# A change to a kernel

A Trainium2 kernel in Tile for eight cores. Each change is traced through the code before it is run; then its result is given, and at the end why.

## The inputs

The reference program's inputs, by name, type and shape, before any split over the cores:

~~~text
x: bfloat16 [16, 128, 96, 96]
L0_conv_ln1_w: bfloat16 [128]
L0_conv_ln1_b: bfloat16 [128]
L0_conv_wq: bfloat16 [128, 128]
L0_conv_wk: bfloat16 [128, 128]
L0_conv_wv: bfloat16 [128, 128]
L0_conv_wp: bfloat16 [128, 128]
L0_conv_ln2_w: bfloat16 [128]
L0_conv_ln2_b: bfloat16 [128]
L0_conv_w_in: bfloat16 [512, 128, 1, 1]
L0_conv_w_dw: bfloat16 [512, 1, 3, 3]
L0_conv_w_out: bfloat16 [128, 512, 1, 1]
~~~

## The kernel

This version passes the check below.

~~~python
import concourse.bass as bass
import concourse.tile as tile
from concourse import mybir
from concourse.libnrt import PhysicalAddress, logical_to_physical_core_id
from concourse.kernels.custom_comms.operand import get_peer_info
F32 = mybir.dt.float32
BF = mybir.dt.bfloat16
H16 = mybir.dt.float16
I32 = mybir.dt.int32
ALU = mybir.AluOpType
ACTF = mybir.ActivationFunctionType
ENG = mybir.EngineType
AX = mybir.AxisListType
C, H, W = 128, 96, 96
NT = H * W
IMGS = 2
NCH = 6
CR = H // NCH
CT = CR * W
HT = 384
TT = CT // 128
NB = 4
VW = 100
EPS = 1e-5
P = "L0_conv_"
def input_shard_spec():
    return {"x": (("core_a", "core_b", "hbm"), None, None, None)}
def kernel(tc, ins, outs):
    nc = tc.nc
    x, out = ins["x"], outs[0]
    V, S, G, PE, SP = nc.vector, nc.scalar, nc.gpsimd, nc.tensor, nc.sync
    NK = IMGS * NCH
    chunks = [(i, k) for i in range(IMGS) for k in range(NCH)]
    recv = nc.dram_tensor("recv", [NK, 7, 128, CT], BF)
    import contextlib
    with contextlib.ExitStack() as ctx:
        const = ctx.enter_context(tc.tile_pool(name="const", bufs=1))
        work = ctx.enter_context(tc.tile_pool(name="work", bufs=2))
        psum = ctx.enter_context(tc.tile_pool(name="psum", bufs=2, space=bass.MemoryType.PSUM))
        turn = [0]
        def pair(dt=F32):
            w = 512 if dt == F32 else 1024
            turn[0] += 1
            return psum.tile([128, 2, w], dt, name="pair", tag=f"pair{turn[0] % 3}", bufs=1)
        def one(dt=F32):
            w = 512 if dt == F32 else 1024
            return psum.tile([128, w], dt, name="one", tag="one", bufs=1)
        xs = [const.tile([128, NT], BF, name=f"x{i}") for i in range(IMGS)]
        def load_x(n):
            i, k = chunks[n]
            xi = x[i].rearrange("c h w -> c (h w)")
            SP.dma_start(out=xs[i][:, k * CT:(k + 1) * CT], in_=xi[:, k * CT:(k + 1) * CT])
        wqkv = const.tile([128, 4, 128], BF, name="wqkv")
        w_in = work.tile([128, NB, 128], BF, name="w_in", tag="fe", bufs=1)
        w_dw = const.tile([128, NB, 3, 3], BF, name="w_dw")
        w_out = work.tile([128, 512], BF, name="w_out", tag="X", bufs=1)
        lnp_b = const.tile([128, 4], BF, name="lnp_b")
        load_x(0)
        load_x(1)
        SP.dma_start(out=w_in[:], in_=ins[P + "w_in"].rearrange("(b o) i p q -> o b (i p q)", b=NB))
        SP.dma_start(out=w_dw[:], in_=ins[P + "w_dw"].rearrange("(b o) i y z -> o b (i y) z", b=NB))
        load_x(2)
        for n, key in enumerate(("ln1_w", "ln1_b", "ln2_w", "ln2_b")):
            SP.dma_start(out=lnp_b[:, n:n + 1], in_=ins[P + key].rearrange("(c o) -> c o", o=1))
        load_x(3)
        for n, key in enumerate(("wq", "wk", "wv", "wp")):
            SP.dma_start(out=wqkv[:, n, :], in_=ins[P + key][:, :])
        load_x(4)
        SP.dma_start(out=w_out[:], in_=ins[P + "w_out"].rearrange("o i p q -> o (i p q)"))
        for n in range(5, NK):
            load_x(n)
        ident = const.tile([128, 128], BF, name="ident")
        identf = const.tile([128, 128], F32, name="identf")
        identh = const.tile([128, 128], H16, name="identh")
        G.memset(identf[:], 0.0)
        G.affine_select(out=identf[:], in_=identf[:], compare_op=ALU.not_equal, fill=1.0, base=0,
                        pattern=[[-1, 128]], channel_multiplier=1)
        cmat = const.tile([128, 128], BF, name="cmat")
        V.tensor_scalar(out=cmat[:], in0=identf[:], scalar1=-1.0 / 128, scalar2=None, op0=ALU.add)
        V.tensor_copy(out=ident[:], in_=identf[:])
        V.tensor_copy(out=identh[:], in_=identf[:])
        onesd = const.tile([128, 1], BF, name="onesd")
        V.memset(onesd[:], 1.0 / 128)
        onesf = const.tile([128, 1], F32, name="onesf")
        V.memset(onesf[:], 1.0)
        nhalf = const.tile([128, TT], F32, name="nhalf")
        G.memset(nhalf[:], -0.5)
        mask = const.tile([128, 8, 16], F32, name="mask")
        G.memset(mask[:], 0.0)
        G.affine_select(out=mask[:], in_=mask[:], compare_op=ALU.is_ge, fill=-1e30, base=0,
                        pattern=[[-16, 8], [0, 16]], channel_multiplier=1)
        G.affine_select(out=mask[:], in_=mask[:], compare_op=ALU.is_ge, fill=-1e30, base=15,
                        pattern=[[16, 8], [0, 16]], channel_multiplier=-1)
        lnp = const.tile([128, 4], F32, name="lnp")
        ln1w, ln1b, ln2w, ln2b = (lnp[:, n:n + 1] for n in range(4))
        st_ = {}
        def ln_center(key, src, p):
            if p == 0:
                st_[key] = [work.tile([128, CT], BF, name="xc", bufs=3)]
            xc = st_[key][0]
            ps = pair()
            for h in range(2):
                o = (2 * p + h) * HT
                PE.matmul(ps[:, h, 0:HT], lhsT=cmat[:], rhs=src[:, o:o + HT], start=True, stop=True)
            S.copy(xc[:, 2 * p * HT:2 * (p + 1) * HT].rearrange("c (h t) -> c h t", h=2), ps[:, :, 0:HT])
        def ln_square(key, first):
            xc = st_[key][0]
            sq = work.tile([128, CT], BF, name="sq", bufs=2)
            if first:
                V.tensor_tensor(out=sq[:], in0=xc[:], in1=xc[:], op=ALU.mult)
            else:
                S.activation(sq[:], xc[:], ACTF.Square)
            st_[key].append(sq)
        def ln_rstd(key, first):
            xc, sq = st_[key]
            vp = one()
            for j in range(TT):
                PE.matmul(vp[:, j:j + 1], lhsT=sq[:, j * 128:(j + 1) * 128], rhs=onesd[:], start=True, stop=True)
            ve = work.tile([128, TT], F32, name="ve", bufs=3)
            V.tensor_scalar(out=ve[:], in0=vp[:, 0:TT], scalar1=EPS, scalar2=None, op0=ALU.add)
            r = work.tile([128, TT], F32, name="r", bufs=3)
            if first:
                S.activation(r[:], ve[:], ACTF.Sqrt)
                V.reciprocal(ve[:], r[:])
                r = ve
            else:
                G.tensor_tensor(out=r[:], in0=ve[:], in1=nhalf[:], op=ALU.pow)
            R = work.tile([128, TT, 128], BF, name="R", bufs=2)
            G.tensor_copy(out=R[:], in_=r[:].unsqueeze(2).to_broadcast([128, TT, 128]))
            st_[key] = [xc, R]
        def ln_apply(key, dst, p):
            xc, R = st_.pop(key) if p else st_[key]
            ps = pair()
            for h in range(2):
                for t in range(3):
                    PE.matmul(ps[:, h, t * 128:(t + 1) * 128], lhsT=R[:, (2 * p + h) * 3 + t, :],
                              rhs=ident[:], start=True, stop=True)
            sl = slice(2 * p * HT, 2 * (p + 1) * HT)
            V.tensor_tensor(out=dst[:, sl].rearrange("c (h t) -> c h t", h=2),
                            in0=xc[:, sl].rearrange("c (h t) -> c h t", h=2),
                            in1=ps[:, :, 0:HT], op=ALU.mult)
        zb = [const.tile([128, H + 2, W], BF, name=f"z{i}") for i in range(IMGS)]
        for i in range(IMGS):
            G.memset(zb[i][:, 0, :], 0.0)
            G.memset(zb[i][:, H + 1, :], 0.0)
        def zrows(i, k):
            return zb[i][:, 1 + k * CR:1 + (k + 1) * CR, :].rearrange("c h w -> c (h w)")
        def xcols(i, k):
            return xs[i][:, k * CT:(k + 1) * CT]
        XW = 132
        gps, xTs = {}, {}
        def p1_a(n):
            for p in range(2):
                ln_center(n, xcols(*chunks[n]), p)
        def p1_sq(n):
            ln_square(n, True)
        def p1_b(n):
            ln_rstd(n, True)
        def p1_c0(n):
            ln_apply(n, zrows(*chunks[n]), 0)
        def p1_c1(n):
            ln_apply(n, zrows(*chunks[n]), 1)
        def p1_d(n):
            zz = zrows(*chunks[n])
            ps = pair(BF)
            for j in range(TT):
                PE.transpose(ps[:, j // 6, (j % 6) * 128:(j % 6 + 1) * 128], zz[:, j * 128:(j + 1) * 128], ident[:])
            xT = xTs[n] = work.tile([128, TT, XW], BF, name="xT", tag="Sm", bufs=3)
            V.memset(xT[:, :, 128:129], 1.0)
            S.copy(xT[:, :, 0:128].rearrange("p (a b) c -> p a b c", a=2),
                   ps[:, :, 0:768].rearrange("p a (b c) -> p a b c", c=128))
        def p1_e(n):
            i, k = chunks[n]
            xT = xTs.pop(n)
            if k == 0:
                gps[i] = psum.tile([128, 512], F32, name="gram", tag="gram", bufs=1)
            for j in range(TT):
                PE.matmul(gps[i][:, 0:129], lhsT=xT[:, j, 0:128], rhs=xT[:, j, 0:129],
                          start=k == 0 and j == 0, stop=k == NCH - 1 and j == TT - 1)
        aw = {}
        def attn_weights():
            V.tensor_copy(out=lnp[:], in_=lnp_b[:])
            tp = pair(BF)
            for n in range(4):
                PE.transpose(tp[:, 0, n * 128:(n + 1) * 128], wqkv[:, n, :], ident[:])
            wT = work.tile([128, 2, 128], F32, name="wqkT", tag="pr", bufs=1)
            V.tensor_copy(out=wT[:], in_=tp[:, 0, 0:256].rearrange("p (a b) -> p a b", a=2))
            wpT = const.tile([128, 128], F32, name="wpT")
            V.tensor_copy(out=wpT[:], in_=tp[:, 0, 384:512])
            wvf = const.tile([128, 128], F32, name="wvf")
            V.tensor_copy(out=wvf[:], in_=wqkv[:, 2, :])
            aT = const.tile([128, 256], F32, name="aT")
            V.tensor_scalar(out=aT[:], in0=wT[:].rearrange("p a b -> p (a b)"), scalar1=ln1w, scalar2=None, op0=ALU.mult)
            bp = one()
            PE.matmul(bp[0:1, 0:256], lhsT=ln1b, rhs=wT[:].rearrange("p a b -> p (a b)"), start=True, stop=True)
            brow = const.tile([1, 256], F32, name="brow")
            V.tensor_copy(out=brow[:], in_=bp[0:1, 0:256])
            aw.update(wpT=wpT, wvf=wvf, aT=aT, brow=brow)
        mts = {}
        def attention(i):
            aT, brow, wpT, wvf = (aw[n] for n in ("aT", "brow", "wpT", "wvf"))
            gs = work.tile([128, 129], F32, name="gs", bufs=1)
            V.tensor_copy(out=gs[:], in_=gps[i][:, 0:129])
            ps = one()
            PE.matmul(ps[0:1, 0:128], lhsT=gs[:, 128:129], rhs=identf[:], start=True, stop=True)
            srow = work.tile([1, 128], F32, name="srow", bufs=1)
            V.tensor_copy(out=srow[:], in_=ps[0:1, 0:128])
            yield
            ps = one()
            PE.matmul(ps[:, 0:256], lhsT=gs[:, 0:128], rhs=aT[:], start=True, stop=False)
            PE.matmul(ps[:, 0:256], lhsT=srow[:], rhs=brow[:], start=False, stop=True)
            qk = work.tile([128, 256], F32, name="qk", bufs=1)
            V.tensor_copy(out=qk[:], in_=ps[:, 0:256])
            yield
            ps = one()
            PE.matmul(ps[0:1, 0:256], lhsT=gs[:, 128:129], rhs=aT[:], start=True, stop=True)
            qk0 = work.tile([1, 256], F32, name="qk0", bufs=1)
            V.scalar_tensor_tensor(out=qk0[:], in0=brow[:], scalar=float(NT), in1=ps[0:1, 0:256], op0=ALU.mult, op1=ALU.add)
            pr = work.tile([128, 256], F32, name="pr", tag="pr", bufs=1)
            V.tensor_tensor(out=pr[:], in0=qk[:], in1=aT[:], op=ALU.mult)
            pr0 = work.tile([1, 256], F32, name="pr0", bufs=1)
            V.tensor_tensor(out=pr0[:], in0=qk0[:], in1=brow[:], op=ALU.mult)
            yield
            ps = one()
            for n in range(2):
                PE.matmul(ps[:, n:n + 1], lhsT=pr[:, n * 128:(n + 1) * 128], rhs=onesf[:], start=True, stop=False)
                PE.matmul(ps[:, n:n + 1], lhsT=pr0[:, n * 128:(n + 1) * 128], rhs=onesf[0:1, :], start=False, stop=True)
            n2 = work.tile([128, 2], F32, name="n2", bufs=1)
            V.tensor_scalar(out=n2[:], in0=ps[:, 0:2], scalar1=1e-24, scalar2=None, op0=ALU.max)
            rn = work.tile([128, 2], F32, name="rn", bufs=1)
            G.tensor_tensor(out=rn[:], in0=n2[:], in1=nhalf[:, 0:2], op=ALU.pow)
            rq = work.tile([128, 1], F32, name="rq", bufs=1)
            V.tensor_scalar(out=rq[:], in0=rn[:, 0:1], scalar1=0.25, scalar2=None, op0=ALU.mult)
            yield
            ps = one()
            PE.matmul(ps[:, 0:128], lhsT=qk[:, 128:256], rhs=aT[:, 0:128], start=True, stop=False)
            PE.matmul(ps[:, 0:128], lhsT=qk0[:, 128:256], rhs=brow[:, 0:128], start=False, stop=True)
            st = work.tile([128, 128], F32, name="st", tag="st", bufs=1)
            V.tensor_scalar(out=st[:], in0=ps[:, 0:128], scalar1=rn[:, 1:2], scalar2=None, op0=ALU.mult)
            yield
            ps = one()
            PE.matmul(ps[:, 0:128], lhsT=st[:], rhs=identf[:], start=True, stop=True)
            lg = work.tile([128, 128], F32, name="lg", tag="lg", bufs=1)
            V.scalar_tensor_tensor(out=lg[:], in0=ps[:, 0:128], scalar=rq[:], in1=mask[:].rearrange("p a b -> p (a b)"),
                                   op0=ALU.mult, op1=ALU.add)
            mx = work.tile([128, 1], F32, name="mx", bufs=1)
            V.tensor_reduce(out=mx[:], in_=lg[:], axis=AX.X, op=ALU.max, negate=True)
            ex = work.tile([128, 128], F32, name="ex", bufs=1)
            sm = work.tile([128, 1], F32, name="sm", bufs=1)
            S.activation(ex[:], lg[:], ACTF.Exp, bias=mx[:], accum_out=sm[:])
            rs = work.tile([128, 1], F32, name="rs", bufs=1)
            V.reciprocal(rs[:], sm[:])
            at = work.tile([128, 128], F32, name="at", tag="lg", bufs=1)
            V.tensor_scalar(out=at[:], in0=ex[:], scalar1=rs[:], scalar2=None, op0=ALU.mult)
            yield
            ps = one()
            PE.matmul(ps[:, 0:128], lhsT=at[:], rhs=wpT[:], start=True, stop=True)
            t1 = work.tile([128, 128], F32, name="t1", tag="st", bufs=1)
            V.tensor_copy(out=t1[:], in_=ps[:, 0:128])
            yield
            ps = one()
            PE.matmul(ps[:, 0:128], lhsT=wvf[:], rhs=t1[:], start=True, stop=True)
            mf = work.tile([128, 128], F32, name="mf", bufs=1)
            V.tensor_copy(out=mf[:], in_=ps[:, 0:128])
            mt = const.tile([128, 128], BF, name=f"mt{i}")
            V.tensor_scalar(out=mt[:], in0=ps[:, 0:128], scalar1=ln1w, scalar2=None, op0=ALU.mult)
            yield
            ps = one()
            PE.matmul(ps[:, 0:1], lhsT=mf[:], rhs=ln1b, start=True, stop=True)
            cst = const.tile([128, 1], F32, name=f"cst{i}")
            V.tensor_copy(out=cst[:], in_=ps[:, 0:1])
            mts[i] = (mt, cst)
            yield
        UT = const.tile([128, NB, 18, 128], H16, name="UT")
        woT = const.tile([128, NB, 128], BF, name="woT")
        def ffn_weights():
            wf = const.tile([128, NB, 3, 3], F32, name="wf")
            V.tensor_copy(out=wf[:], in_=w_dw[:])
            u = const.tile([128, NB, 6, 3], F32, name="u")
            g0, g1, g2 = (wf[:, :, n, :] for n in range(3))
            t = const.tile([128, NB, 3], F32, name="ut")
            def ts(o, i0, s):
                V.tensor_scalar(out=o, in0=i0, scalar1=s, scalar2=None, op0=ALU.mult)
            def stt(o, i0, s, i1):
                V.scalar_tensor_tensor(out=o, in0=i0, scalar=s, in1=i1, op0=ALU.mult, op1=ALU.add)
            ts(u[:, :, 0, :], g0, 0.25)
            V.tensor_tensor(out=t[:], in0=g0, in1=g2, op=ALU.add)
            ts(t[:], t[:], -1.0 / 6)
            stt(u[:, :, 1, :], g1, -1.0 / 6, t[:])
            stt(u[:, :, 2, :], g1, 1.0 / 6, t[:])
            t2 = const.tile([128, NB, 3], F32, name="ut2")
            ts(t2[:], g0, 1.0 / 24)
            stt(t2[:], g2, 1.0 / 6, t2[:])
            stt(u[:, :, 3, :], g1, 1.0 / 12, t2[:])
            stt(u[:, :, 4, :], g1, -1.0 / 12, t2[:])
            V.tensor_copy(out=u[:, :, 5, :], in_=g2)
            for b in range(NB):
                for g in range(3):
                    wu = work.tile([128, 6, 128], H16, name="wu", tag="h768", bufs=2)
                    ug = u[:, b, 2 * g:2 * g + 2, :].rearrange("p a b -> p (a b)")
                    G.tensor_tensor(out=wu[:], in0=w_in[:, b, :].unsqueeze(1).to_broadcast([128, 6, 128]),
                                    in1=ug.unsqueeze(2).to_broadcast([128, 6, 128]), op=ALU.mult)
                    yield
                    ps = pair(H16)[:, 0, :]
                    for n in range(6):
                        PE.transpose(ps[:, n * 128:(n + 1) * 128], wu[:, n, :], identh[:])
                    S.copy(UT[:, b, g * 6:(g + 1) * 6, :].rearrange("p a c -> p (a c)"), ps[:, 0:768])
            tp = one(BF)
            for b in range(NB):
                PE.transpose(tp[:, b * 128:(b + 1) * 128], w_out[:, b * 128:(b + 1) * 128], ident[:])
            V.tensor_copy(out=woT[:].rearrange("p a b -> p (a b)"), in_=tp[:, 0:512])
        def p2_a(n, p):
            i, k = chunks[n]
            mt, cst = mts[i]
            zz, xk = zrows(i, k), xcols(i, k)
            ps = pair()
            for h in range(2):
                o = (2 * p + h) * HT
                PE.matmul(ps[:, h, 0:HT], lhsT=mt[:], rhs=zz[:, o:o + HT], start=True, stop=True)
            xv = xk[:, 2 * p * HT:2 * (p + 1) * HT].rearrange("c (h t) -> c h t", h=2)
            V.scalar_tensor_tensor(out=xv, in0=ps[:, :, 0:HT], scalar=cst[:], in1=xv, op0=ALU.add, op1=ALU.add)
        def p2_b(n, p):
            ln_center(("2", n), xcols(*chunks[n]), p)
        def p2_sq(n, first=False):
            ln_square(("2", n), first)
        def p2_c(n, first=False):
            ln_rstd(("2", n), first)
        def p2_d(n, p, eng=G):
            zz = zrows(*chunks[n])
            ln_apply(("2", n), zz, p)
            if p:
                eng.tensor_scalar(out=zz, in0=zz, scalar1=ln2w, scalar2=ln2b, op0=ALU.mult, op1=ALU.add)
        Vt = [const.tile([128, 6, 4, VW], H16, name=f"V{n}") for n in range(2)]
        for t in Vt:
            G.memset(t[:, :, :, 0:2], 0.0)
            G.memset(t[:, :, :, 98:100], 0.0)
        def v_chunk(n, eng=G):
            i, k = chunks[n]
            vt = Vt[n % 2]
            z = zb[i]
            r0 = k * CR
            def fourth_rows(r):
                return z[:, r:r + 13, :][:, 0:13:4, :]
            def vo(j):
                return vt[:, j, :, 2:98]
            z4 = work.tile([128, 2, 4, W], H16, name="z4", tag="h768", bufs=2)
            fe = work.tile([128, 2, 4, W], H16, name="fe", tag="fe", bufs=1)
            for e in range(2):
                V.tensor_scalar(out=z4[:, e], in0=fourth_rows(r0 + 1 + e), scalar1=4.0, scalar2=None, op0=ALU.mult)
            for e in range(2):
                V.tensor_tensor(out=fe[:, e], in0=fourth_rows(r0 + 3 + e), in1=z4[:, e], op=ALU.subtract)
            eng.tensor_tensor(out=vo(1), in0=fe[:, 1], in1=fe[:, 0], op=ALU.add)
            eng.tensor_tensor(out=vo(2), in0=fe[:, 1], in1=fe[:, 0], op=ALU.subtract)
            yield
            D = work.tile([128, 4, 4, W], H16, name="D", bufs=1)
            V.tensor_tensor(out=D[:].rearrange("c i t w -> c t i w"),
                            in0=z[:, r0 + 2:r0 + 18, :].rearrange("c (t i) w -> c t i w", i=4),
                            in1=z[:, r0:r0 + 16, :].rearrange("c (t i) w -> c t i w", i=4), op=ALU.subtract)
            D2 = work.tile([128, 4, W], H16, name="D2", bufs=1)
            V.tensor_scalar(out=D2[:], in0=D[:, 1], scalar1=2.0, scalar2=None, op0=ALU.mult)
            eng.tensor_tensor(out=vo(3), in0=D[:, 2], in1=D2[:], op=ALU.add)
            eng.tensor_tensor(out=vo(4), in0=D[:, 2], in1=D2[:], op=ALU.subtract)
            yield
            D4 = work.tile([128, 2, 4, W], H16, name="D4", tag="h768", bufs=2)
            V.tensor_scalar(out=D4[:], in0=D[:, 0:2], scalar1=4.0, scalar2=None, op0=ALU.mult)
            for n, j in enumerate((0, 5)):
                V.tensor_tensor(out=vo(j), in0=D[:, 2 + n], in1=D4[:, n], op=ALU.subtract)
            yield
        h3s, sms = {}, {}
        def unit(n, b, g):
            if b == 0 and g == 0:
                h3s[n] = work.tile([128, 4, NB, HT], BF, name="h3", tag="h3", bufs=2)
            if b % 2 == 0 and g == 0:
                sms[n, b // 2] = work.tile([128, 6, 2, HT], H16, name="Sm", tag="Sm", bufs=3)
            vt, Sm = Vt[n % 2], sms[n, b // 2]
            low = Sm[:, 0:4].rearrange("c (a e) b t -> c a e b t", e=2)
            js, dst = (((1, 2), low[:, :, 0, b % 2]), ((3, 4), low[:, :, 1, b % 2]), ((5, 0), Sm[:, 4:6, b % 2]))[g]
            ps = pair()
            for h, j in enumerate(js):
                for dx in range(3):
                    PE.matmul(ps[:, h, 0:HT], lhsT=UT[:, b, j * 3 + dx, :], rhs=vt[:, j, :, 1 + dx:97 + dx],
                              start=dx == 0, stop=dx == 2)
            S.copy(dst, ps[:, :, 0:HT])
        def combine(n, s, b=None):
            Sm = sms[n, s]
            w = HT if b is not None else 2 * HT
            Q = work.tile([128, 5, 2 * HT], H16, name="Q", bufs=1)[:, :, 0:w]
            X = work.tile([128, 2, 2 * HT], H16, name="X", tag="X", bufs=1)[:, :, 0:w]
            M = Sm[:, :, b, :] if b is not None else Sm[:].rearrange("c s b t -> c s (b t)")
            V.tensor_tensor(out=Q[:, 0:3:2], in0=M[:, 0:2], in1=M[:, 2:4], op=ALU.subtract)
            G.tensor_scalar(out=X[:, 0], in0=Q[:, 2], scalar1=2.0, scalar2=0.0, op0=ALU.mult, op1=ALU.add)
            yield
            V.tensor_tensor(out=Q[:, 1:5:3], in0=M[:, 0:2], in1=M[:, 2:4], op=ALU.add)
            G.tensor_scalar(out=X[:, 1], in0=Q[:, 4], scalar1=4.0, scalar2=0.0, op0=ALU.mult, op1=ALU.add)
            yield
            V.tensor_scalar(out=Q[:, 3], in0=Q[:, 2], scalar1=8.0, scalar2=None, op0=ALU.mult)
            yield
            V.tensor_tensor(out=M[:, 2:4], in0=Q[:, 0:2], in1=Q[:, 3:5], op=ALU.add)
            yield
            V.tensor_tensor(out=M[:, 4:6], in0=M[:, 2:4], in1=M[:, 4:6], op=ALU.add)
            yield
            V.tensor_tensor(out=M[:, 0:2], in0=Q[:, 0:2], in1=X, op=ALU.add)
            yield
        def gelu(n, s, e, b=None):
            Sm = sms[n, s]
            bs = slice(0, 2) if b is None else slice(b, b + 1)
            S.activation(h3s[n][:, 2 * e:2 * e + 2, 2 * s + bs.start:2 * s + bs.stop, :], Sm[:, 4 * e:4 * e + 2, bs], ACTF.Gelu)
        def project(n, p):
            i, k = chunks[n]
            h3 = h3s[n]
            xr = xcols(i, k).rearrange("c (t i w) -> c i t w", i=4, w=W)
            slots, rows = (((3, 2), slice(0, 4, 3)), ((0, 1), slice(1, 3)))[p]
            ps = pair()
            for h, q in enumerate(slots):
                for b in range(NB):
                    PE.matmul(ps[:, h, 0:HT], lhsT=woT[:, b, :], rhs=h3[:, q, b, :], start=b == 0, stop=b == NB - 1)
            V.tensor_tensor(out=xr[:, rows], in0=ps[:, :, 0:HT].rearrange("c a (t w) -> c a t w", w=W),
                            in1=xr[:, rows], op=ALU.add)
        def project_rows(n):
            i, k = chunks[n]
            h3 = h3s[n]
            pss = [pair(), pair()]
            def mm(p, b):
                for h in range(2):
                    t = slice((2 * p + h) * W, (2 * p + h + 1) * W)
                    PE.matmul(pss[p][:, h, 0:W], lhsT=woT[:, b, :], rhs=h3[:, 3, b, t], start=b == 0, stop=False)
                    PE.matmul(pss[p][:, h, W:4 * W].rearrange("c (i w) -> c i w", w=W), lhsT=woT[:, b, :],
                              rhs=h3[:, 0:3, b, t], start=False, stop=b == NB - 1)
            for b in range(NB - 1):
                for p in range(2):
                    mm(p, b)
            yield
            for p in range(2):
                mm(p, NB - 1)
                xv = xcols(i, k)[:, 2 * p * HT:2 * (p + 1) * HT].rearrange("c (h t) -> c h t", h=2)
                V.tensor_tensor(out=xv, in0=pss[p][:, :, 0:HT], in1=xv, op=ALU.add)
                yield
        outv = out.rearrange("n c h w -> n c (h w)")
        def peer_of(arm, rank):
            return PhysicalAddress.from_phys(
                logical_to_physical_core_id(arm.logical - arm.logical % 8 + rank, arm.node_id_4), node_id=arm.node_id_4)
        ND = NK - 2
        HC = CT // 2
        pieces = [(n, 0, CT) for n in range(ND)] + [(n, p * HC, HC) for n in range(ND, NK) for p in range(2)]
        spare = [zb[0][:].rearrange("c h w -> c (h w)"), xs[0], zb[1][:].rearrange("c h w -> c (h w)")]
        places = [[(0, 0, 7)], [(1, 0, 7)], [(2, 0, 7)], [(0, 7, 5), (1, 7, 2)]]
        lands = [t[:, 0:12 * HC] for t in spare]
        def landing(q):
            if q < ND:
                return [recv[q, r] for r in range(7)]
            return [spare[t][:, (a + r) * HC:(a + r + 1) * HC] for t, a, w in places[q - ND] for r in range(w)]
        def send(cc, q):
            n, o, w = pieces[q]
            i, k = chunks[n]
            ob = xcols(i, k)[:, o:o + w]
            sem = cc.sems[q if q < ND else q - ND]
            for arm in tc.SwitchCoreId([ENG.Pool, ENG.SP]):
                rank = arm.logical % 8
                if rank:
                    peer = get_peer_info(arm.pa, peer_of(arm, 0))
                    cc.remote_dma(landing(q)[rank - 1], ob, remote_sem=sem, pid=peer.peer_pid,
                                  routing_id=peer.peer_routing_id, dma_engine_mask=peer.peer_dma_mask)
                else:
                    SP.dma_start(out=outv[i, :, k * CT + o:k * CT + o + w], in_=ob)
                    if q in (0, ND):
                        cc.wait_entry_barrier(synchronizes=[recv[0]] if q == 0 else lands)
        def collect(cc, q):
            n, o, w = pieces[q]
            i, k = chunks[n]
            sem = cc.sems[q if q < ND else q - ND]
            for arm in tc.SwitchCoreId([ENG.Pool, ENG.SP]):
                if arm.logical % 8 == 0:
                    total = sum(get_peer_info(peer_of(arm, r), arm.pa).peer_dma_mask.bit_count() for r in range(1, 8))
                    dst = outv.rearrange("(r a) c t -> a r c t", a=IMGS)[i, 1:8, :, k * CT + o:k * CT + o + w]
                    if q < ND:
                        cc.wait_inc(sem, total, acquire=[recv[q]])
                        SP.dma_start(out=dst, in_=recv[q])
                        continue
                    srcs = [spare[t][:, a * HC:(a + m) * HC] for t, a, m in places[q - ND]]
                    cc.wait_inc(sem, total, acquire=srcs)
                    r = 0
                    for (_, _, m), src in zip(places[q - ND], srcs):
                        SP.dma_start(out=dst[r:r + m].rearrange("r c t -> c r t"), in_=src.rearrange("c (r t) -> c r t", r=m))
                        r += m
        def run(gen, steps):
            for _ in range(steps):
                if next(gen, gen) is gen:
                    return
        weights = ffn_weights()
        att = [attention(0), attention(1)]
        T2 = 12
        ENGS = {ENG.PE, ENG.Activation, ENG.DVE, ENG.Pool}
        with tc.manual_schedule(engines=ENGS):
            for t in range(T2 + 5):
                if t == 3:
                    attn_weights()
                def p1(d, stage):
                    if 0 <= t - d < NK:
                        stage(t - d)
                def p2(d, stage, *args):
                    if 0 <= t - T2 - d < 3:
                        stage(t - T2 - d, *args)
                def side(k):
                    if 10 <= t < T2:
                        run(att[0], 1)
                    if t >= NK + 4 and k > 2:
                        run(att[1], 1)
                p2(0, p2_a, 0)
                p2(0, p2_a, 1)
                p1(0, p1_a)
                side(0)
                p2(1, p2_b, 0)
                p2(1, p2_b, 1)
                if t < T2 + 5:
                    p2(3, p2_d, 0, V)
                p1(2, p1_c0)
                side(1)
                p2(2, p2_c, True)
                p1(1, p1_b)
                side(2)
                p1(3, p1_d)
                side(3)
                p2(3, p2_d, 1, V)
                p1(2, p1_c1)
                p2(1, p2_sq, True)
                p1(0, p1_sq)
                side(4)
                p1(4, p1_e)
                side(5)
                if t >= 6:
                    run(weights, 1 if t < T2 - 2 else 2)
                if t == T2 - 1:
                    run(att[0], 99)
            run(weights, 99)
            run(v_chunk(0, V), 9)
            with contextlib.ExitStack() as open_cc:
                cc = open_cc.enter_context(tc.collective(replica_groups=[list(range(8))], shared_outs=[recv[:]], sems=ND))
                prev = iter(())
                def finish(m):
                    project(m, 1)
                    if m < ND:
                        send(cc, m)
                    else:
                        for p in range(2):
                            send(cc, m + p)
                EARLY = NK - 3
                for n in range(NK - 1):
                    m2 = n + 2 if n + 2 < NK else None
                    m3 = n + 3 if n + 3 < NK else None
                    vg = v_chunk(n + 1)
                    def at():
                        if n < 2:
                            run(att[1], 1)
                    unit(n, 0, 0)
                    run(prev, 2)
                    if m3:
                        p2_a(m3, 0)
                    at()
                    unit(n, 0, 1)
                    run(prev, 1)
                    if m3:
                        p2_a(m3, 1)
                    run(prev, 1)
                    unit(n, 0, 2)
                    if n:
                        gelu(n - 1, 0, 1)
                    at()
                    if m2:
                        p2_d(m2, 0)
                    run(prev, 1)
                    if 1 < n <= EARLY:
                        project(n - 2, 0)
                    unit(n, 1, 0)
                    if m2:
                        p2_d(m2, 1)
                    run(prev, 1)
                    unit(n, 1, 1)
                    if m3:
                        p2_b(m3, 0)
                    if n:
                        gelu(n - 1, 0, 0)
                    at()
                    unit(n, 1, 2)
                    run(vg, 1)
                    if n:
                        gelu(n - 1, 1, 1)
                    if 1 < n <= EARLY:
                        finish(n - 2)
                    run(vg, 1)
                    if m3:
                        p2_b(m3, 1)
                    unit(n, 2, 0)
                    comb = combine(n, 0)
                    run(comb, 1)
                    run(comb, 1)
                    at()
                    unit(n, 2, 1)
                    if m3:
                        p2_sq(m3)
                    run(vg, 1)
                    run(comb, 1)
                    unit(n, 2, 2)
                    if n:
                        gelu(n - 1, 1, 0)
                    run(comb, 1)
                    if n >= EARLY:
                        project(n - 1, 0)
                    unit(n, 3, 0)
                    run(comb, 1)
                    at()
                    if n > 1:
                        collect(cc, n - 2)
                    if n >= EARLY:
                        finish(n - 1)
                    unit(n, 3, 1)
                    if m3:
                        p2_c(m3)
                    run(comb, 1)
                    prev = combine(n, 1)
                    unit(n, 3, 2)
                n = NK - 1
                collect(cc, ND - 1)
                open_cc.close()
                cc = open_cc.enter_context(tc.collective(replica_groups=[list(range(8))], shared_outs=lands, sems=4,
                                                         stream="tail"))
                unit(n, 0, 0)
                run(prev, 3)
                gelu(n - 1, 0, 1)
                unit(n, 0, 1)
                run(prev, 1)
                unit(n, 0, 2)
                run(prev, 2)
                gelu(n - 1, 0, 0)
                unit(n, 1, 0)
                unit(n, 1, 1)
                gelu(n - 1, 1, 1)
                unit(n, 1, 2)
                gelu(n - 1, 1, 0)
                comb = combine(n, 0)
                run(comb, 2)
                unit(n, 2, 0)
                project(n - 1, 0)
                unit(n, 2, 1)
                finish(n - 1)
                run(comb, 9)
                unit(n, 2, 2)
                for p in range(2):
                    collect(cc, ND + p)
                unit(n, 3, 0)
                gelu(n, 0, 1)
                unit(n, 3, 1)
                gelu(n, 0, 0)
                comb = combine(n, 1, 0)
                run(comb, 3)
                unit(n, 3, 2)
                run(comb, 9)
                for e in (1, 0):
                    gelu(n, 1, e, 0)
                run(combine(n, 1, 1), 9)
                out_rows = project_rows(n)
                run(out_rows, 1)
                for e in (1, 0):
                    gelu(n, 1, e, 1)
                for p in range(2):
                    run(out_rows, 1)
                    send(cc, ND + 2 + p)
                for p in range(2):
                    collect(cc, ND + 2 + p)
~~~

## The check

Each version is built for the chip and then run in the instruction-level simulator with its race detector on. The run must end, and the outputs must be finite and agree with the reference within bounds. A version can fail by a data race, a semaphore race, a deadlock, NaN or inf, wrong values, a read of memory that it has not written, or a refusal by the build. The simulator fills memory that was never written with NaN and refuses most reads of bytes that still belong to an earlier tile. Tile gives a tile its slot at its first write; tiles of one tag take their slots in the order in which the code first writes them, while other ready work may be reordered; a deadlock over slots is found when the kernel is built. The race detector takes semaphore waits and drains, with what follows from them, as order. Queue order serves between TensorE's matmuls and transposes, except in the row-tile case below; on another engine it does not order a compute instruction's write after an earlier compute instruction's read, whatever the distance. It also counts as data races, when nothing orders them, two engines on one PSUM bank and 32-partition quadrant, reads included; two matmuls from different row tiles of one tiling mode into one bank and quadrant; and two Pool instructions in which different Q7 cores both read or both write the same 16 partitions, the cores being counted from each operand's start partition. A wait on an engine's compute instruction covers its earlier compute instructions. Most reads of SBUF or PSUM bytes last written under another tensor's name are refused, padding included.

## Change 1, to the kernel above

~~~diff
--- before.py
+++ after.py
@@ -488,51 +488,26 @@
                     return
         weights = ffn_weights()
         att = [attention(0), attention(1)]
-        T2 = 12
         ENGS = {ENG.PE, ENG.Activation, ENG.DVE, ENG.Pool}
+        def first_half(i):
+            for t in range(NCH + 4):
+                for d, stage in ((0, p1_a), (2, p1_c0), (1, p1_b), (3, p1_d), (2, p1_c1), (0, p1_sq), (4, p1_e)):
+                    if 0 <= t - d < NCH:
+                        stage(i * NCH + t - d)
+                if i == 0 and t == 3:
+                    attn_weights()
+        first_half(0)
+        run(att[0], 99)
+        for t in range(6):
+            for d, stage in ((0, lambda m: (p2_a(m, 0), p2_a(m, 1))), (1, lambda m: (p2_b(m, 0), p2_b(m, 1))),
+                             (2, lambda m: p2_c(m, True)), (3, lambda m: (p2_d(m, 0, V), p2_d(m, 1, V))),
+                             (1, lambda m: p2_sq(m, True))):
+                if 0 <= t - d < 3:
+                    stage(t - d)
+        run(weights, 99)
+        run(v_chunk(0, V), 9)
+        first_half(1)
         with tc.manual_schedule(engines=ENGS):
-            for t in range(T2 + 5):
-                if t == 3:
-                    attn_weights()
-                def p1(d, stage):
-                    if 0 <= t - d < NK:
-                        stage(t - d)
-                def p2(d, stage, *args):
-                    if 0 <= t - T2 - d < 3:
-                        stage(t - T2 - d, *args)
-                def side(k):
-                    if 10 <= t < T2:
-                        run(att[0], 1)
-                    if t >= NK + 4 and k > 2:
-                        run(att[1], 1)
-                p2(0, p2_a, 0)
-                p2(0, p2_a, 1)
-                p1(0, p1_a)
-                side(0)
-                p2(1, p2_b, 0)
-                p2(1, p2_b, 1)
-                if t < T2 + 5:
-                    p2(3, p2_d, 0, V)
-                p1(2, p1_c0)
-                side(1)
-                p2(2, p2_c, True)
-                p1(1, p1_b)
-                side(2)
-                p1(3, p1_d)
-                side(3)
-                p2(3, p2_d, 1, V)
-                p1(2, p1_c1)
-                p2(1, p2_sq, True)
-                p1(0, p1_sq)
-                side(4)
-                p1(4, p1_e)
-                side(5)
-                if t >= 6:
-                    run(weights, 1 if t < T2 - 2 else 2)
-                if t == T2 - 1:
-                    run(att[0], 99)
-            run(weights, 99)
-            run(v_chunk(0, V), 9)
             with contextlib.ExitStack() as open_cc:
                 cc = open_cc.enter_context(tc.collective(replica_groups=[list(range(8))], shared_outs=[recv[:]], sems=ND))
                 prev = iter(())
@@ -545,7 +520,7 @@
                             send(cc, m + p)
                 EARLY = NK - 3
                 for n in range(NK - 1):
-                    m2 = n + 2 if n + 2 < NK else None
+                    m2 = n + 2 if 0 < n < NK - 2 else None
                     m3 = n + 3 if n + 3 < NK else None
                     vg = v_chunk(n + 1)
                     def at():
~~~

### Trace

1. The diff, in order.
 - `T2 = 12` is removed, with the one prologue loop that mixed both images inside `manual_schedule`.
 - `first_half(i)` is added: p1 stages for six chunks on `xs[i]`, `zb[i]`, `gps[i]`, tags `xc`, `sq`, `R`, `Sm`, `pair0..2`, `one`, `gram`; `attn_weights()` follows t=3 of image 0.
 - Then come `run(att[0], 99)`, a six-trip p2 loop for chunks 0..2, the weights, `v_chunk(0, V)` and `first_half(1)`, all outside the manual block.
 - The manual block now starts at the collective.
 - `m2` becomes None at n=0.

2. Names. Is `T2` still read? Its uses, among them the loop bound, `p2`, `side` and the weights line, are all removed. `NCH`, `st_`, `chunks`, `run`, `weights` and `att` are bound earlier. Both lambdas take `m` and close over functions only. No operand shape changes: every stage body is untouched, so no new instruction form appears.

3. Trips of `first_half(0)`.
 - t=0: `p1_a(0)`, `p1_sq(0)`.
 - t=1: `p1_a(1)`, `p1_b(0)`, `p1_sq(1)`.
 - t=2: a(2), c0(0), b(1), c1(0), sq(2).
 - t=4: a(4), c0(2), b(3), d(1), c1(2), sq(4), e(0).
 - t=9: only e(5), with `stop` at k=5.
 Each stage finds its `st_` entry: `ln_square` appends sq, `ln_rstd` unpacks two, `ln_apply` with p=0 reads and with p=1 pops. Image 1 runs the same with n=6..11; e(6) has k=0, so `gps[1]` starts fresh.

4. Is `lnp` written before use? `attn_weights` at t=3 writes lnp, wpT, wvf, aT and brow; the first readers are `attention(0)` and `p2_d`, both later in code. p1 reads none of them.

5. Slots outside the manual order: can a deadlock form? Code order is tested for feasibility first.
 - `xc`, 3 slots: a(t) takes the slot of xc(t-3), last read by c1(t-3) in trip t-1. Closed.
 - `sq`, 2: b(t-1) reads sq(t-1) before sq(t) is written.
 - `R`, 2: b(t-1) writes R(t-1) while R(t-2) is live; R(t-3) ended in trip t-1.
 - `Sm` as xT, 3: at most two are live.
 - `pair`: each is evacuated before its turn returns; in `attn_weights` `tp` is read out with no other pair taken.
 - `one`: each is evacuated within its step.
 - `gram`, 1: gps[1] is first written in `first_half(1)`, after attention(0) copied gps[0] to gs.
 Tiles of a tag are first written in code order, so the earliest unscheduled instruction always finds its predecessors scheduled and its slot releasable. Reordering of other work cannot close a cycle.

6. The p2 loop: t=0 a(0); t=1 a(1), b(0), sq(0); t=2 a(2), b(1), c(0), sq(1); t=3 b(2), c(1), d(0), sq(2); t=4 c(2), d(1); t=5 d(2). In t=3 `xc` holds chunks 0, 1, 2, exactly three slots, the p1 ones having been popped. R(1) is written while R(0) lives: two. mts[0] exists since `run(att[0], 99)` exhausts nine yields. Does p2_a spoil an input of p1? It overwrites `xcols` of image 0, whose p1 reads are all earlier in code; `first_half(1)` uses xs[1] only. Tile tracks that write after read.

7. Tags shared by different names. `fe` holds w_in, then fe of v_chunk(0): `run(weights, 99)` comes first, so all readers of w_in precede. `X` holds w_out, read at the end of the weights, before the first `combine`. `pr` holds wqkT, read by the brow matmul, before attention's pr. `h768` holds wu, then z4 and D4, in order. `Sm` holds xT of image 1, then the first Sm of `unit(0,0,0)`, which waits for the release. Closed.

8. v_chunk(0) reads z rows 0..17: row 0 is zeroed, 1..16 are chunk 0, 17 is chunk 1's first row. Both have passed d. Afterwards Vt[0] is untouched until v_chunk(2) at n=1, as before.

9. `m2` and double application. Was chunk 2's d already run? The old loop reached t=16, so d covered chunks 0 and 1, and n=0 did chunk 2. Now t=5 does chunk 2 and n=0 skips it. n=1 gives m2=3, with `st_[("2",3)]` set at n=0 by b, sq, c of m3=3; n=9 gives 11; n=10 gives None in both. v_chunk(1) at n=0 needs chunk 2's row, already done. No chunk is normalised twice or missed.

10. Attention(1). Formerly three steps ran at t=16. Now none run before the loop. `at()` is called five times per n, for n=0 and 1: ten calls against nine yields. Step 8 sets mt1 and step 9 sets `mts[1]`, in the ninth call at n=1. First reader: p2_a(6), at n=3. Closed; the tenth call simply returns. Its `one()` tiles are read out within a step, and p2_c's vp lies outside any step.

11. Could the free scheduler split an accumulation? In attention's n2 step, column 1's `start=True` clears bits for the whole bank; if it slid ahead of column 0's pr0 matmul, column 0 would be overwritten, and that pr0 input becomes ready later than pr. Tile's bank tracking keeps two TensorE instructions on one bank of a tensor in queue order, so code order stands. gram has its bank alone (3×2 + 1 + 1 = 8 banks), so interleaved work cannot clear its bits; the Trainium skill's PSUM page limits a `first_mm` clear to its own bank and quadrants.

12. Removed waits and engine races. No hand semaphore lived in the removed block. Cross-engine and same-engine orders there come from Tile's tracked accesses, in or out of the manual block. All Pool operands start at partition 0, so the Q7 cores keep their own 16 partitions. The collective opens with the same sems=ND and recv; the tail is untouched. Every core runs the same program, so the entry barrier is met.

13. Weighing. No fault was found. The riskiest new access is p2_d(2) in the prologue against the loop's own; `0 < n < NK - 2` closes it. Next is the late mts[1], closed by ten `at()` calls against nine yields. What remains is unseen behaviour of Tile around a manual block that begins midway. The forecast is a pass.

Verdict before the run: it passes the check (chance of passing: 86 in 100).

### Result

The version passed the check.

## Why change 1 passed

A near version deadlocked:

~~~text
concourse.bass_interp.DeadlockException: Deadlock detected!
Tile xT_1358 (needed by I-1359, InstMemset from kernel.py::169) is waiting for a slot of tag 'Sm' of pool 'work' (bufs=3); all of that tag's slots are held by xT_1153, xT_1216, xT_1292.
Tile pair_1104 (needed by I-1105, InstMatmult from kernel.py::104) is waiting for a slot of tag 'pair2' of pool 'psum' (bufs=1); all of that tag's slots are held by pair_1061.
Tile xc_1056 (needed by I-1060, InstTensorCopy from kernel.py::105) is waiting for a slot of tag 'xc' (without tag= or offset=, a tile's tag is its name) of pool 'work' (bufs=3); all of that tag's slots are held by xc_1014, xc_1025, xc_770.
[cut]
~~~

From that version to this one:

~~~diff
--- before.py
+++ after.py
@@ -499,9 +499,9 @@
         first_half(0)
         run(att[0], 99)
-        for t in range(5):
+        for t in range(6):
             for d, stage in ((0, lambda m: (p2_a(m, 0), p2_a(m, 1))), (1, lambda m: (p2_b(m, 0), p2_b(m, 1))),
                              (2, lambda m: p2_c(m, True)), (3, lambda m: (p2_d(m, 0, V), p2_d(m, 1, V))),
                              (1, lambda m: p2_sq(m, True))):
-                if 0 <= t - d < 3 and (d < 3 or t - d < 2):
+                if 0 <= t - d < 3:
                     stage(t - d)
         run(weights, 99)
@@ -521,5 +521,5 @@
                 EARLY = NK - 3
                 for n in range(NK - 1):
-                    m2 = n + 2 if n + 2 < NK else None
+                    m2 = n + 2 if 0 < n < NK - 2 else None
                     m3 = n + 3 if n + 3 < NK else None
                     vg = v_chunk(n + 1)
~~~

The place that could break is tag `xc` of pool `work`, `bufs=3`. A slot is held from `ln_center`'s first write until `ln_apply` with p=1 has read it. In the near version the p2 loop ran `range(5)` and barred `p2_d` for the third chunk by `t - d < 2`, so chunk 2's `xc` stayed live through `first_half(1)`; its reader stood in the main loop at n=0.

That left two slots for image 1. In `first_half`, trip t writes `xc` of chunk t in `p1_a`, before `p1_c1` of chunk t-2 in the same trip. Three are live at that point, so the third waits on a reader queued behind it. The message fits: `xc_1056`, needed by `I-1060`, an `InstTensorCopy`, finds `xc_770` (chunk 2's, by counting the code's tiles and instructions back from `xc_1014`), `xc_1014` and `xc_1025` (chunks 6 and 7) holding all three; `pair2` and `Sm` queue up behind. The matmul pair filled for that copy cannot drain, and the `pair()` of `p1_c1` for chunk 6, three turns later, needs the same tag, so the reader that would free an `xc` slot cannot run.

Here `range(6)` and `if 0 <= t - d < 3:` run `p2_d(2)` at t=5, so all three slots are free when `first_half(1)` begins. `m2 = n + 2 if 0 < n < NK - 2 else None` then prevents a second `p2_d(2)`. The deciding rule, slots given at first write in code order, is in the check's text; the count comes from the code.

The trace in hindsight. The forecast was right. Steps 5 and 6 decided it: at most three `xc` in each phase, with chunk 2's finished at t=5 before `first_half(1)`. Step 5 did not say that the margin there is nil, which the near version shows.

Step 9's "n=10 gives None in both" is true: the main loop is `range(NK - 1)` with NK=12, so n=10 runs, and both forms give None there. Step 10's "ten calls against nine yields" recounts correctly: nine `yield` lines in `attention`, five `at()` per n. Step 2 is false in a detail: the p2 loop has five lambdas, not two, and the one for `p2_d` also closes over the engine handle `V`. Step 4 is false in a detail: the first reader of `lnp` is `attn_weights` itself, which scales `aT` by `ln1w` and multiplies by `ln1b` after writing `lnp`. Neither slip touches the verdict.

Step 13's doubt about a manual block that begins midway is settled for the build and the simulator, not for the chip.

To carry over. When a pipelined loop is split into phases, count for each tag the tiles whose last reader lies beyond the next phase, and add them to the next phase's own peak before comparing with `bufs`.
